# A change to a kernel

A Trainium2 kernel in raw Bass. Each change is traced through the code before it is run; then its result is given, and at the end why.

## The inputs

From the reference program:

~~~python
kernel_name = 'mk_recurrent_d2_jaxref_r8_f5b4fe'
~~~

The reference program's inputs, by name, type and shape:

~~~text
L0_attn_hidden_states: float32 [8, 256, 256]
L0_attn_Wq: float32 [3072, 256]
L0_attn_Wk: float32 [3072, 256]
L0_attn_Wv: float32 [2048, 256]
L0_attn_Wo: float32 [256, 2048]
L0_ffn_wq_gate: int32 [704, 256]
L0_ffn_s_gate: float32 [704]
L0_ffn_wq_up: int32 [704, 256]
L0_ffn_s_up: float32 [704]
L0_ffn_wq_down: int32 [256, 704]
L0_ffn_s_down: float32 [256]
L1_attn_w_qkv: float32 [768, 256]
L1_attn_q_norm_w: float32 [16]
L1_attn_k_norm_w: float32 [16]
L1_attn_w_proj: float32 [256, 256]
L1_attn_b_proj: float32 [256]
L1_ffn_router_w: float32 [8, 256]
L1_ffn_gate_w: float32 [8, 256, 176]
L1_ffn_up_w: float32 [8, 256, 176]
L1_ffn_down_w: float32 [8, 176, 256]
L1_ffn_s_gate_w: float32 [256, 352]
L1_ffn_s_gate_b: float32 [352]
L1_ffn_s_up_w: float32 [256, 352]
L1_ffn_s_up_b: float32 [352]
L1_ffn_s_down_w: float32 [352, 256]
L1_ffn_s_down_b: float32 [256]
~~~

## The kernel

This version passes the check below. Parts that the changes do not touch are left out, as marked.

~~~python
from contextlib import ExitStack
import math
import concourse.bass as bass
from concourse import mybir
F32 = mybir.dt.float32
F32R = mybir.dt.float32r
I32 = mybir.dt.int32
ALU = mybir.AluOpType
ACT = mybir.ActivationFunctionType
AX = mybir.AxisListType
P = 128
D = 256
KC = D // P
NTOK, SEQ, BATCH = 2048, 256, 8
NT = NTOK // P
STEP = 512
NSTEP = NTOK // STEP
# ... lines 18 to 25 left out
H1, D1 = 16, 16
# ... lines 27 to 36 left out
TB = SEQ // P
# ... lines 38 to 41 left out
NCHUNK, CHUNK = 10, 512
# ... lines 43 to 53 left out
class Names:
    def __init__(self, nc, ctx, prefix):
        self.nc, self.ctx, self.prefix = nc, ctx, prefix
    def sb(self, name, shape, dt=F32, shift=0):
        size = math.prod(shape[1:])
        whole = self.ctx.enter_context(self.nc.sbuf_tensor(self.prefix + name, [shape[0], -(-(size + shift) // LINE) * LINE], dt))
        flat = whole[:, shift:shift + size]
        if len(shape) == 2:
            return flat
        names = "abcdef"[:len(shape) - 1]
        return flat.rearrange(f"p ({' '.join(names)}) -> p {' '.join(names)}", **dict(zip(names[1:], shape[2:])))
    def ps(self, name, shape=(P, 512)):
        return self.ctx.enter_context(self.nc.psum_tensor(self.prefix + name, list(shape), F32))
    def sem(self, name):
        return self.ctx.enter_context(self.nc.semaphore(self.prefix + name))
# ... lines 69 to 72 left out
        self.ident = n.sb("ident", [P, P])
        self.nqk, self.bp, self.db = (n.sb(s, [P, D]) for s in ("nqk", "bp", "db"))
# ... lines 75 to 113 left out
def stage_first(nc, a, sh, s0, xn_dram, g_dram, wgu_dram, wd_dram, w1_dram, wp_dram):
# ... lines 115 to 117 left out
    NHID, NRAW, NSPLIT = 3, 4, 3
# ... lines 119 to 127 left out
    with ExitStack() as ctx:
        n = Names(nc, ctx, "f_")
        x, ident, xs = sh.x1, sh.ident, s0.xs
# ... lines 131 to 148 left out
        S = {s: n.sem(s) for s in ("ones_set", "table_set", "id_in", "own", "consts", "ve_ready", "rs_ready", "xn_ready", "turned", "xs_hi", "xs_lo",
                                   "scale_in", "sd_in", "padded", "w_hi", "w_lo", "d_hi", "d_lo", "nqk_raw", "up_full", "act_ready",
                                   "prod", "hid_hi", "hid_lo", "down_done", "y_ready", "y_act", "y_out",
                                   "const_in", "piece_hi", "piece_lo", "rw_hi", "const_done")}
# ... lines 153 to 156 left out
        def part(i, row, t):
# ... lines 158 to 169 left out
        with nc.Block() as block:
            @block.sync
            def _(sp):
# ... lines 173 to 199 left out
                sp.dma_start(ident[:, :], a["ident"]).then_inc(S["id_in"], 16)
# ... lines 201 to 209 left out
                sp.dma_start(sd[:, :], sd_in.rearrange("(o n) -> o n", o=1).broadcast_to([P, D])).then_inc(S["sd_in"], 16)
                for to, name in ((nw, "norm_w"), (sh.bp, "b_proj"), (sh.db, "down_b"), (sh.rank, "rank")):
                    sp.dma_start(to[:, :], a[name].broadcast_to([P, to.shape[1]])).then_inc(S["const_in"], 16)
                sp.dma_start(rr[:, :, :], a["router"].rearrange("(c p) e -> p c e", p=P)).then_inc(S["const_in"], 16)
                sp.dma_start(sh.bias[:, :, :], a["shared_bias"].rearrange("t p i -> p t i")).then_inc(S["const_in"], 16)
# ... lines 215 to 241 left out
            def _(pool):
# ... lines 243 to 250 left out
                for K in range(L):
# ... lines 252 to 258 left out
                    if K == 4:
                        pool.wait_ge(S["const_in"], 96)
                        pool.tensor_tensor(sh.nqk[:, :], nw[:, 0:D], nw[:, D:2 * D], ALU.mult).then_inc(S["nqk_raw"], 1)
                        pool.tensor_scalar(sh.bp[:, :], sh.bp[:, :], 0.5, None, ALU.mult).then_inc(S["const_done"], 1)
                        pool.wait_ge(S["nqk_raw"], 1)
                        pool.tensor_scalar(sh.nqk[:, :], sh.nqk[:, :], SCALE1, None, ALU.mult).then_inc(S["const_done"], 1)
            @block.scalar
            def _(act):
                def weights_hi(k):
                    for i in range(2):
                        if k == 0:
                            act.wait_ge(w_in[i], 16)
                        act.activation(part(i, w[i][:, 0, :], k), part(i, raw[i][:, :], k), ACT.Copy, bias=-128.0).then_inc(S["w_hi"], 1)
                def down_hi(k):
                    if k == 0:
                        act.wait_ge(w_in[2], 32)
                    act.activation(part(2, w[2][:, 0, :], k), part(2, raw[2][:, :], k), ACT.Copy, bias=-128.0).then_inc(S["d_hi"], 1)
# ... lines 276 to 295 left out
                for K in range(L):
# ... lines 297 to 319 left out
                    if K == 4:
                        act.wait_ge(S["const_in"], 96)
                        act.activation(sh.rw[:, 0, :, :], rr[:, :, :], ACT.Copy).then_inc(S["rw_hi"], 1)
                y_silu(NSTEP - 1)
            @block.vector
            def _(dve):
                steps = [0]
                def own(i):
                    steps[0] += 1
                    i.then_inc(S["own"], 1)
                    dve.wait_ge(S["own"], steps[0])
                def stats_x(si):
# ... lines 332 to 341 left out
                    dve.tensor_scalar(ve[:, :], mv[:, :, 1], LN_EPS, None, ALU.add).then_inc(S["ve_ready"], 1)
# ... lines 343 to 369 left out
                def y_sum(si):
# ... lines 371 to 375 left out
                    for i in range(2):
                        dve.tensor_tensor(y[:, si % 2, i, :].rearrange("p (t d) -> p t d", t=2), Y[i][:, :].rearrange("p (t d) -> p t d", t=2),
                                          sd[:, :].unsqueeze(1).broadcast_to([P, 2, D]), ALU.mult).then_inc(S["y_ready"], 1)
# ... lines 379 to 389 left out
                for K in range(L):
# ... lines 391 to 412 left out
                    if K == 5:
                        dve.wait_ge(S["rw_hi"], 1)
                        dve.tensor_tensor(sh.rw[:, 1, :, :], rr[:, :, :], sh.rw[:, 0, :, :], ALU.subtract).then_inc(S["const_done"], 1)
                        dve.tensor_scalar(sh.half_bias[:, :], sh.bias[:, :, 0], 0.5, None, ALU.mult).then_inc(S["const_done"], 1)
# ... lines 417 to 472 left out
def stage_attention0(nc, a, sh, s0, l1, xn_dram, g_dram, w1_dram, wp_dram, wgu_dram):
    UN = 2 * HG
    N = NST * UN
    NJ = 4
# ... lines 477 to 484 left out
        own = st if u < 5 else st + 1
        before = [(FIRST[u], own)] if 0 <= own < NST else []
        after = []
# ... lines 488 to 521 left out
    with ExitStack() as ctx:
        n_ = Names(nc, ctx, "a0_")
        weights, sacc = a["w0"], sh.x1
        ident, tab, wh, wl, xs = sh.ident, s0.tab, sh.wh, sh.wl, s0.xs
# ... lines 526 to 543 left out
        S = {s: n_.sem(s) for s in (
            "w_hi", "w_lo", "job_full", "job_free", "job_hi", "rot_add", "rot_hi", "rot_lo", "score_full",
            "max_ready", "exp_ready", "sum_inv", "norm_ready", "turn_full", "turn_hi", "turn_free", "pv_done", "out_hi",
            "out_free", "zeroed", "own", "half_ready", "gated", "merged")}
# ... lines 548 to 558 left out
        with nc.Block() as block:
            @block.sync
            def _(sp):
# ... lines 562 to 571 left out
                def stack_k(d, j):
# ... lines 573 to 575 left out
                    for part, copies in ((0, 2), (1, 1)):
                        for r in range(2):
                            for copy in range(copies):
                                at = HALF * (2 * copy + r)
                                sp.dma_start(sk[at:at + HALF, part, j, :].bitcast(F32),
                                             rot["k"][HALF * j:HALF * (j + 1), 2 * (1 - part) + r, :]).then_inc(kstack_in[j], 16)
                def stack_q(d, j):
# ... lines 583 to 585 left out
                    for part in range(2):
                        for r in range(2):
                            at = HALF * (2 * part + r)
                            sp.dma_start(sq[at:at + HALF, j, :].bitcast(F32),
                                         rot["q"][HALF * j:HALF * (j + 1), 2 * (1 - part) + r, :]).then_inc(qstack_in[j], 16)
# ... lines 591 to 602 left out
                for st in range(-1, NST - 1):
                    d = st + 1
                    base = (d // NSTEP - 1) * NCHUNK if d % NSTEP == 0 else (d // NSTEP) * NCHUNK
# ... lines 606 to 643 left out
            def _(pool):
                def rotate(d, q, i):
# ... lines 646 to 648 left out
                    pool.tensor_tensor(r[:, 1, :], r[:, 1, :], r[:, 3, :], ALU.add).then_inc(S["rot_add"], 1)
# ... lines 650 to 659 left out
                def merge(d, i):
# ... lines 661 to 668 left out
                    pool.tensor_tensor(acc, acc, xg[0], ALU.add).then_inc(S["merged"], 1)
# ... lines 670 to 742 left out
            def _(dve):
                dve.memset(sk[DR:P, 1, :, :].bitcast(F32), 0.0).then_inc(S["zeroed"], 1)
                def job_out(job):
                    name, d = job
                    bank, i = PJ[JOB[job] % NJ], int(name[-1])
                    if name[0] == "r":
                        q = name[1]
                        half = int(name[2])
# ... lines 751 to 760 left out
                    elif name[0] == "o":
# ... lines 762 to 764 left out
                        part = bank[:, :].rearrange("p (t d) -> p t d", t=2)
# ... lines 766 to 779 left out
                def own(i):
                    steps[0] += 1
                    i.then_inc(S["own"], 1)
                    dve.wait_ge(S["own"], steps[0])
                def stats_x(m):
# ... lines 785 to 787 left out
                    stats_rows(dve, own, l1, sacc[:, m * TB:(m + 1) * TB, :]).then_inc(l1.ve_ready, 1)
                def norm_x(m):
                    dve.wait_ge(l1.rs_ready, m + 1)
                    root_rows(dve, own, l1)
                    norm_rows(dve, l1, sacc[:, m * TB:(m + 1) * TB, :]).then_inc(l1.xn_ready, 1)
                def rotate(d, q, i):
# ... lines 794 to 796 left out
                    dve.tensor_tensor(r[:, 1, :], r[:, 1, :], r[:, 3, :], ALU.add).then_inc(S["rot_add"], 1)
# ... lines 798 to 936 left out
def stage_layer1(nc, sh, l1, wgu_dram, wd_dram, ct_dram, qs_dram, ks_dram, out):
    N = BATCH * H1
    L = MT * NSTEP
    NJ, NPS, NSTK, NGU, ND, NCB, NHID = 3, 1, 4, 3, 3, 3, 3
    PER_LOAD = 2
# ... lines 942 to 964 left out
    PIECES = [x for K in range(L + 2) for x in (("g", K), ("G", K), ("D0", K - 2), ("u", K), ("U", K), ("D1", K - 2))
# ... lines 966 to 977 left out
    for s in range(NSTEP):
        items = ITEMS[2 * H1 * s - 12]
# ... lines 980 to 988 left out
    SUM_AT = {AT["D1", MT * (s + 1) - 1] + 1: s for s in range(NSTEP)}
    MERGE_AT = {max(n + 2, 2 * H1 * (s + 1) + 6) + 2 * i: (s, i) for n, s in SUM_AT.items() for i in range(4)}
# ... lines 991 to 1006 left out
    CB_COUNT, at = [], [0] * NCB
    for j in range(ME * NSTEP):
        at[j % NCB] += 16 * len(experts(j % ME))
        CB_COUNT.append(at[j % NCB])
    with ExitStack() as ctx:
        n_ = Names(nc, ctx, "l1_")
        x1, ident, w, wp, pt, wgu, xt = sh.x1, sh.ident, l1.w, l1.wp, l1.pt, l1.wgu, l1.xt
        s1 = n_.sb("s1", [P, 2, TT, D])
        xs = n_.sb("xs", [P, 2, 2, KC, STEP], F32R)
        qk, sqr = n_.sb("qk", [P, TB, 2 * D]), n_.sb("sqr", [P, TB, 2 * D])
        ss, rq, tq, three_halves = (n_.sb(s, [P, 4 * H1]) for s in ("ss", "rq", "tq", "three_halves"))
        tqk = n_.sb("tqk", [P, 2, 2, 2, SEQ], F32R)
        zq, sk = n_.sb("zq", [P, 2, NSTK, SEQ], F32R), n_.sb("sk", [P, NSTK, SEQ], F32R, shift=OFF)
        vc = n_.sb("vc", [P, 2, TB, H1, D1], F32R)
        vp = n_.sb("vp", [P, TB, VG, VBLK], F32R, shift=OFF)
        pr = n_.sb("pr", [P, 3, 2, SEQ])
        ot = n_.sb("ot", [P, 2, VG, SEQ], F32R, shift=OFF)
# ... lines 1024 to 1040 left out
        zq_in, sk_in = ([n_.sem(f"{s}_in{i}") for i in range(NSTK // PER_LOAD)] for s in ("zq", "sk"))
        tqk_out = [n_.sem(f"tqk_out{i}") for i in range(2)]
        d_in, cb_in = ([n_.sem(f"{s}_in{i}") for i in range(3)] for s in ("d", "cb"))
        ct_stored = [n_.sem(f"ct_stored{i}") for i in range(2)]
        S = {s: n_.sem(s) for s in (
            "own", "consts", "zeroed", "vp_zeroed", "job_full", "xs_hi", "v_hi", "spread",
            "sq_ready", "ms_ready", "newton", "scaled", "weighted", "turned_hi",
            "score_full", "max_ready", "exp_ready", "sum_inv", "norm_ready", "turn_full", "turn_hi", "turn_free",
            "pv_done", "out_hi", "out_free", "tanh_ready", "gate_done", "cmul", "hid_hi", "hid_lo", "down_done",
            "lg_exp", "cm_ready", "y_ready", "y_tanh", "y_act", "gated", "merged", "last_merged", "stored")}
        def wait_free(engine, item):
            i = JOB[item]
            engine.wait_ge(job_free[i % NJ], i // NJ + 1)
        def wait_full(engine, item):
            engine.wait_ge(S["job_full"], JOB[item] + 1)
        def stack_of(i):
            return i % (NSTK // PER_LOAD)
        def bank_of(item):
            return PJ[JOB[item] % NJ] if item in JOB else None
        def free_of(item):
            return job_free[JOB[item] % NJ]
        def tokens(m, t):
            at = (m % 2) * SEQ + t * P
# ... lines 1064 to 1066 left out
        with nc.Block() as block:
            @block.sync
            def _(sp):
# ... lines 1070 to 1083 left out
                def load_cb(K):
# ... lines 1085 to 1087 left out
                        sp.wait_ge(S["cmul"], j - NCB + 1)
                    for e, lo, hi in experts(k - NSH):
                        sp.dma_start(cb[lo:hi, j % NCB, :], ct_dram[s % 2, e:e + 1, :].broadcast_to([hi - lo, STEP]))\
                          .then_inc(cb_in[j % NCB], 16)
                def store_stack(m, half):
# ... lines 1093 to 1099 stand in the diff
                    at = slice(pair % NSTK, pair % NSTK + PER_LOAD)
                    if p % 4 == 0:
                        sp.wait_ge(tqk_out[p // 4], 16 * 4 * (m + 1))
                    if pair >= NSTK:
                        sp.wait_ge(S["score_full"], 2 * (pair + PER_LOAD - NSTK))
# ... lines 1105 to 1112 stand in the diff
                def transfers(n):
                    m, u = n // H1 + 1, n % H1
                    if m < BATCH and u - 1 in X_AT(m):
                        store_stack(m, X_AT(m).index(u - 1))
                    if n % (2 * PER_LOAD) == 0 and 0 <= n // (2 * PER_LOAD) + 1 < N // (2 * PER_LOAD):
                        load_stack(n // (2 * PER_LOAD) + 1)
# ... lines 1119 to 1131 left out
                for K in range(L + 1):
# ... lines 1133 to 1135 left out
                    if K >= 1:
                        stack_until(AT["D1", K - 1 - ND] if K > ND else SLOTS[0])
# ... lines 1138 to 1150 left out
            def _(pool):
# ... lines 1152 to 1154 left out
                def root_rms(m, i):
# ... lines 1156 to 1158 left out
                    pool.tensor_tensor(tq[:, :], rq[:, :], rq[:, :], ALU.mult).then_inc(S["newton"], 1)
                    pool.wait_ge(S["newton"], k + 1)
                    pool.tensor_tensor(tq[:, :], tq[:, :], ss[:, :], ALU.mult).then_inc(S["newton"], 1)
                    pool.wait_ge(S["newton"], k + 2)
                    pool.tensor_tensor(tq[:, :], three_halves[:, :], tq[:, :], ALU.subtract).then_inc(S["newton"], 1)
                    pool.wait_ge(S["newton"], k + 3)
                    pool.tensor_tensor(rq[:, :], rq[:, :], tq[:, :], ALU.mult).then_inc(S["newton"], 1)
                    if i < 2:
                        pool.wait_ge(S["newton"], k + 4)
                def weigh(m):
                    pool.wait_ge(S["scaled"], m + 1)
                    pool.tensor_tensor(qk[:, :, 0:D], qk[:, :, 0:D], sh.nqk[:, :].unsqueeze(1).broadcast_to([P, TB, D]), ALU.mult)\
                        .then_inc(S["weighted"], 1)
                def spread(m, a):
                    if a == 0:
                        wait_free(pool, ("V", m))
                        pool.wait_ge(S["v_hi"], m + 1)
                    if m == 0 and a == 0:
                        pool.wait_ge(S["vp_zeroed"], 1)
                    if m >= 1:
                        pool.wait_ge(S["pv_done"], H1 * (m - 1) + 4 * a + 4)
                    for part in range(2):
                        to = vp[:, :, a, :].rearrange("p t (e w) -> p t e w", w=VSTRIDE)[:, :, :, part * D1:(part + 1) * D1]
                        i = pool.tensor_copy(to, vc[:, part, :, 4 * a:4 * a + 4, :])
                    i.then_inc(S["spread"], 1)
                def normalise(n):
                    pool.wait_ge(S["sum_inv"], n + 1)
                    e = pr[:, n % 3]
                    pool.tensor_tensor(e, e, ri[:, n % 3, :].unsqueeze(2).broadcast_to([P, 2, SEQ]), ALU.mult)\
# ... lines 1188 to 1201 left out
                def merge(s, i):
# ... lines 1203 to 1205 left out
                    pool.tensor_tensor(x1[:, at, :], x1[:, at, :], yy, ALU.add).then_inc(S["merged"], 1)
# ... lines 1207 to 1210 left out
                for n in SLOTS:
                    b, u = divmod(n, H1)
# ... lines 1213 to 1236 left out
            def _(act):
                def job_out(item):
                    name, m = item
                    bank = bank_of(item)
                    if name == "T":
                        wait_full(act, item)
                        act.activation(xs[:, m // 2 % 2, 0, :, (m % 2) * SEQ:(m % 2 + 1) * SEQ],
# ... lines 1244 to 1246 left out
                        if m >= 1:
                            act.wait_ge(S["spread"], VG * m)
                        act.activation(vc[:, 0].rearrange("p t h d -> p (t h d)"), bank[:, :], ACT.Copy).then_inc(S["v_hi"], 1)
                    elif name[0] == "Q":
                        wait_full(act, item)
                        if m >= 1:
                            act.wait_ge(S["ms_ready"], m)
                        act.activation(sqr[:, int(name[1]), :], bank[:, :], ACT.Square).then_inc(S["sq_ready"], 1)
                    elif name[0] == "X":
                        half = int(name[1])
                        wait_full(act, item)
                        if m >= 1:
                            act.wait_ge(tqk_out[half], 16 * 4 * m)
                        act.activation(tqk[:, half, :, 0, :], bank[:, :].rearrange("p (r n) -> p r n", r=2), ACT.Copy).then_inc(S["turned_hi"], 1)
                    elif name == "C":
# ... lines 1262 to 1264 left out
                        act.activation(ct[:, :], bank[0:E, :], ACT.Copy, scale=0.5).then_inc(free_of(item), 1)
                    elif name == "G":
# ... lines 1267 to 1272 left out
                        if is_shared(m):
# ... lines 1274 to 1276 left out
                            act.activation(gz[:, :], bank[:, :], ACT.Identity, bias=sh.half_bias[:, k:k + 1], scale=0.5)
                            act.activation(gt[:, m % 2, :], bank[:, :], ACT.Tanh, bias=sh.half_bias[:, k:k + 1], scale=0.5)\
                               .then_inc(free_of(item), 1)
                        else:
                            act.activation(gt[:, m % 2, :], bank[:, :], ACT.Tanh, scale=0.5).then_inc(S["tanh_ready"], 1)
                def exps(n):
# ... lines 1283 to 1285 left out
                    for t in range(2):
                        i = act.activation(pr[:, n % 3, t, :], PS[n % NPS][:, t * SEQ:(t + 1) * SEQ], ACT.Exp,
# ... lines 1288 to 1294 left out
                def out_hi(g):
# ... lines 1296 to 1298 left out
                    act.activation(ot[:, 0, g % VG, :], PO[:, 0:SEQ], ACT.Copy).then_inc(S["out_hi"], 1)
# ... lines 1300 to 1312 left out
                for n in SLOTS:
                    b, u = divmod(n, H1)
                    s, r = divmod(n + 12, 2 * H1)
# ... lines 1316 to 1334 left out
            def _(dve):
                steps = [0]
                def own(i):
                    steps[0] += 1
                    i.then_inc(S["own"], 1)
                    dve.wait_ge(S["own"], steps[0])
                def stats_x(m):
                    dve.wait_ge(l1.rs_ready, m)
                    stats_rows(dve, own, l1, x1[:, m * TB:(m + 1) * TB, :]).then_inc(l1.ve_ready, 1)
                def norm_x(m):
# ... lines 1345 to 1347 left out
                    norm_rows(dve, l1, x1[:, m * TB:(m + 1) * TB, :]).then_inc(l1.xn_ready, 1)
                def job_out(item):
                    name, m = item
                    bank = bank_of(item)
                    if name == "T":
                        at = slice((m % 2) * SEQ, (m % 2 + 1) * SEQ)
                        dve.wait_ge(S["xs_hi"], m + 1)
                        dve.tensor_tensor(xs[:, m // 2 % 2, 1, :, at], bank[:, :].rearrange("p (c n) -> p c n", c=KC),
                                          xs[:, m // 2 % 2, 0, :, at], ALU.subtract).then_inc(free_of(item), 1)
                    elif name == "V":
                        dve.wait_ge(S["v_hi"], m + 1)
                        dve.tensor_tensor(vc[:, 1].rearrange("p t h d -> p (t h d)"), bank[:, :],
                                          vc[:, 0].rearrange("p t h d -> p (t h d)"), ALU.subtract).then_inc(free_of(item), 1)
                    elif name[0] == "Q":
                        t = int(name[1])
                        dve.wait_ge(S["sq_ready"], m * TB + t + 1)
                        if m >= 1 and t == 0:
                            wait_full(dve, ("X1", m - 1))
                        dve.tensor_copy(qk[:, t, :], bank[:, :]).then_inc(free_of(item), 1)
                    elif name[0] == "X":
                        half = int(name[1])
                        dve.wait_ge(S["turned_hi"], 2 * m + half + 1)
                        dve.tensor_tensor(tqk[:, half, :, 1, :], bank[:, :].rearrange("p (r n) -> p r n", r=2),
                                          tqk[:, half, :, 0, :], ALU.subtract).then_inc(free_of(item), 1)
                    elif name[0] == "P":
                        t = int(name[1])
                        s = m // 2
# ... lines 1375 to 1377 left out
                        dve.scalar_tensor_tensor(out=s1[:, s % 2, 2 * (m % 2) + t, :], in0=bank[:, 0:D], scalar=0.5, in1=sh.bp[:, :],
                                                 op0=ALU.mult, op1=ALU.add).then_inc(free_of(item), 1)
                    elif name == "L":
# ... lines 1381 to 1383 left out
                        own(dve.tensor_tensor(lg[:, :, :], lg[:, :, :], logits[:, :, 0, :], ALU.add))
                        own(dve.tensor_reduce(m1[:, :], lg[:, :, :], AX.X, ALU.max))
                        dve.tensor_tensor(lg[:, :, :], lg[:, :, :], rows(m1[:, :]), ALU.subtract).then_inc(free_of(item), 1)
                    elif name == "G":
                        if is_shared(m):
# ... lines 1389 to 1391 left out
                            dve.scalar_tensor_tensor(out=ga[:, m % 2, :], in0=gt[:, m % 2, :], scalar=1.0, in1=gz[:, :],
                                                     op0=ALU.add, op1=ALU.mult).then_inc(S["gate_done"], 1)
                        else:
# ... lines 1395 to 1397 left out
                            dve.scalar_tensor_tensor(out=ga[:, m % 2, :], in0=gt[:, m % 2, :], scalar=1.0, in1=bank[:, :],
                                                     op0=ALU.add, op1=ALU.mult).then_inc(free_of(item), 1)
                    elif name == "U":
                        wait_full(dve, item)
                        if is_shared(m):
                            dve.wait_ge(S["gate_done"], shared_before(m) + 1)
                            dve.scalar_tensor_tensor(out=ga[:, m % 2, :], in0=bank[:, :], scalar=sh.bias[:, m % MT, 1:2],
                                                     in1=ga[:, m % 2, :], op0=ALU.add, op1=ALU.mult).then_inc(free_of(item), 1)
                        else:
                            wait_free(dve, ("G", m))
                            dve.tensor_tensor(ga[:, m % 2, :], ga[:, m % 2, :], bank[:, :], ALU.mult).then_inc(free_of(item), 1)
                def sum_squares(m):
                    dve.wait_ge(S["sq_ready"], (m + 1) * TB)
                    own(dve.tensor_reduce(ss[:, :].rearrange("p (g q) -> p g q", q=4), sqr[:, :, :].rearrange("p t (g d q) -> p (t g) q d", d=D1, q=4), AX.X, ALU.add))
                    own(dve.tensor_scalar(ss[:, :], ss[:, :], 0.5 / D1, RMS_EPS / 2, ALU.mult, ALU.add))
                    dve.tensor_scalar(rq[:, :].bitcast(I32), ss[:, :].bitcast(I32), -0.5, ROOT_BITS, ALU.mult, ALU.add)\
                       .then_inc(S["ms_ready"], 1)
                def scale_rows(m):
                    dve.wait_ge(S["newton"], 12 * (m + 1))
                    for name in ("Q0", "Q1"):
                        wait_free(dve, (name, m))
                    dve.tensor_tensor(qk[:, :, :].rearrange("p t (g d q) -> p (t g) d q", d=D1, q=4),
                                      qk[:, :, :].rearrange("p t (g d q) -> p (t g) d q", d=D1, q=4),
                                      rq[:, :].rearrange("p (g q) -> p g q", q=4).unsqueeze(2).broadcast_to([P, 16, D1, 4]), ALU.mult).then_inc(S["scaled"], 1)
                def rows(ap):
                    return ap.unsqueeze(2).broadcast_to([P, TT, E])
                ranks = sh.rank[:, :].unsqueeze(1).broadcast_to([P, TT, E])
                def routing(s, part):
                    if part == 0:
                        dve.wait_ge(S["lg_exp"], s + 1)
                        own(dve.tensor_reduce(m1[:, :], lg[:, :, :], AX.X, ALU.max))
                        own(dve.tensor_tensor(eq[:, :, :], lg[:, :, :], rows(m1[:, :]), ALU.is_equal))
                        own(dve.tensor_tensor(eq[:, :, :], eq[:, :, :], ranks, ALU.mult))
                        own(dve.tensor_reduce(m1[:, :], eq[:, :, :], AX.X, ALU.max))
                        own(dve.tensor_tensor(oh[:, :, :], eq[:, :, :], rows(m1[:, :]), ALU.is_equal))
                        own(dve.scalar_tensor_tensor(out=eq[:, :, :], in0=oh[:, :, :], scalar=-2.0, in1=lg[:, :, :],
                                                     op0=ALU.mult, op1=ALU.add))
                    elif part == 1:
                        own(dve.tensor_reduce(m1[:, :], eq[:, :, :], AX.X, ALU.max))
                        own(dve.tensor_tensor(eq[:, :, :], eq[:, :, :], rows(m1[:, :]), ALU.is_equal))
                        own(dve.tensor_tensor(eq[:, :, :], eq[:, :, :], ranks, ALU.mult))
                        own(dve.tensor_reduce(m1[:, :], eq[:, :, :], AX.X, ALU.max))
                        own(dve.tensor_tensor(oh2[:, :, :], eq[:, :, :], rows(m1[:, :]), ALU.is_equal))
                        own(dve.tensor_tensor(oh2[:, :, :], oh2[:, :, :], oh[:, :, :], ALU.add))
                    else:
                        own(dve.tensor_tensor(oh2[:, :, :], oh2[:, :, :], lg[:, :, :], ALU.mult))
                        own(dve.tensor_reduce(m1[:, :], oh2[:, :, :], AX.X, ALU.add))
# ... lines 1445 to 1448 left out
                def out_lo(g):
                    dve.wait_ge(S["out_hi"], g + 1)
                    dve.tensor_tensor(ot[:, 1, g % VG, :], PO[:, 0:SEQ], ot[:, 0, g % VG, :], ALU.subtract).then_inc(S["out_free"], 1)
                def y_sum(s):
                    for i in range(2):
# ... lines 1454 to 1456 left out
                        dve.tensor_tensor(y[:, i, :].rearrange("p (t d) -> p t d", t=2), Y[i][:, :].rearrange("p (t d) -> p t d", t=2),
                                          sh.db[:, :].unsqueeze(1).broadcast_to([P, 2, D]), ALU.add).then_inc(S["y_ready"], 1)
                def y_act(s):
                    for i in range(2):
                        dve.wait_ge(S["y_tanh"], 2 * s + i + 1)
                        dve.scalar_tensor_tensor(out=y[:, i, :], in0=yt[:, i, :], scalar=1.0, in1=y[:, i, :],
                                                 op0=ALU.add, op1=ALU.mult).then_inc(S["y_act"], 1)
                job_out(("T", 0))
                norm_x(1)
                for n in SLOTS:
                    b, u = divmod(n, H1)
# ... lines 1468 to 1470 left out
                    if 0 <= n + 1 < N:
                        dve.wait_ge(S["score_full"], n + 2)
                        dve.tensor_reduce(nb[:, (n + 1) % 3, :], PS[(n + 1) % NPS][:, :].rearrange("p (t k) -> p t k", t=2), AX.X,
# ... lines 1474 to 1489 left out
                    if b + 1 < BATCH:
                        if u == (4 if b < 0 else 2):
                            sum_squares(b + 1)
                        if u == 4 and b < 0:
                            dve.memset(zq[64:P, 0].bitcast(F32), 0.0).then_inc(S["zeroed"], 1)
                            dve.memset(zq[0:64, 1].bitcast(F32), 0.0).then_inc(S["zeroed"], 1)
# ... lines 1496 to 1514 left out
                dve.tensor_tensor(x1[:, last:, :], x1[:, last:, :], yy, ALU.add).then_inc(S["last_merged"], 1)
            @block.tensor
            def _(pe):
                def do_item(item):
                    name, m = item
                    if name[0] == "D":
                        half = int(name[1])
# ... lines 1522 to 1524 left out
                        if k == 0 and s >= 1:
                            pe.wait_ge(S["y_ready"], 2 * (s - 1) + half + 1)
                        wh, wl = (wd[:, m % ND, q, :] for q in range(2))
                        for tt in (2 * half, 2 * half + 1):
                            o = Y[half][:, (tt % 2) * D:(tt % 2 + 1) * D]
# ... lines 1530 to 1539 left out
                    if name == "T":
                        pe.wait_ge(l1.xn_ready, m + 1)
                        for c in range(KC):
                            for t in range(TB):
                                i = pe.transpose(bank[:, c * SEQ + t * P:c * SEQ + (t + 1) * P], xt[:, t, c * P:(c + 1) * P], ident[:, :])
# ... lines 1545 to 1550 left out
                    elif name == "V":
                        for t in range(TB):
                            for c in range(KC):
                                i = product(pe, bank[:, t * D:(t + 1) * D], [xs[:, m // 2 % 2, q, c, tokens(m, t)] for q in range(2)],
                                            [w[:, q, c, 2 * D:3 * D] for q in range(2)], c == 0, c == KC - 1)
                    elif name[0] == "X":
                        half = int(name[1])
                        pe.wait_ge(S["weighted"], m + 1)
                        for part in range(2):
                            for t in range(TB):
                                at = part * D + half * P
                                i = pe.transpose(bank[:, part * SEQ + t * P:part * SEQ + (t + 1) * P], qk[:, t, at:at + P], ident[:, :])
                    elif name[0] == "P":
                        t = int(name[1])
                        pe.wait_ge(S["out_free"], VG * (m + 1))
                        for a in range(VG):
                            i = product(pe, bank[:, 0:D], [ot[:, q, a, t * P:(t + 1) * P] for q in range(2)],
                                        [wp[:, q, a, :] for q in range(2)], a == 0, a == VG - 1)
                    elif name in "lL":
                        for j in range(2):
                            wait_free(pe, ("T", 2 * m + j))
                        for t in ((0, 1) if name == "l" else (2, 3)):
                            both = bank[:, t * 2 * E:(t + 1) * 2 * E]
                            for c in range(KC):
                                pe.matmul(both.rearrange("p (q e) -> p q e", q=2), xs[:, m % 2, 0, c, t * P:(t + 1) * P], sh.rw[:, :, c, :],
                                          start=(c == 0), stop=False, skip_group_check=True)
                            for c in range(KC):
                                i = pe.matmul(both[:, 0:E], xs[:, m % 2, 1, c, t * P:(t + 1) * P], sh.rw[:, 0, c, :],
                                              start=False, stop=(c == KC - 1), skip_group_check=True)
                    elif name == "C":
                        pe.wait_ge(S["cm_ready"], m + 1)
                        for t in range(TT):
                            i = pe.transpose(bank[0:E, t * P:(t + 1) * P], oh[:, t, :], ident[:, :])
# ... lines 1584 to 1596 left out
                def scores(n):
                    m, u = divmod(n, H1)
                    r = n // 2 % NSTK
                    if n >= NPS:
                        pe.wait_ge(S["exp_ready"], n - NPS + 1)
                    if n == 0:
                        pe.wait_ge(S["zeroed"], 2)
                    if u % (2 * PER_LOAD) == 0:
                        i = n // (2 * PER_LOAD)
                        pe.wait_ge(zq_in[stack_of(i)], 16 * 2 * (n // (2 * NSTK) + 1))
                        pe.wait_ge(sk_in[stack_of(i)], 16 * (n // (2 * NSTK) + 1))
                    for t in range(2):
                        i = pe.matmul(PS[n % NPS][:, t * SEQ:(t + 1) * SEQ], zq[:, u % 2, r, t * P:(t + 1) * P], sk[:, r, :],
                                      start=True, stop=True)
                    i.then_inc(S["score_full"], 1)
                def turn(n):
                    pe.wait_ge(S["norm_ready"], n + 1)
                    if n >= 1:
                        pe.wait_ge(S["turn_free"], n)
                    for kc in range(2):
                        for t in range(2):
                            i = pe.transpose(PT[:, kc * SEQ + t * P:kc * SEQ + (t + 1) * P], pr[:, n % 3, t, kc * P:(kc + 1) * P],
                                             ident[:, :])
                    i.then_inc(S["turn_full"], 1)
                def values(n):
                    m, u = divmod(n, H1)
# ... lines 1623 to 1628 left out
                    for kc in range(2):
                        for q in range(2):
                            i = pe.matmul(PO[:, 0:SEQ], vp[:, kc, a, e * P:(e + 1) * P], pt[:, n % 2, q, kc * SEQ:(kc + 1) * SEQ],
# ... lines 1632 to 1652 left out
def program(nc, a, out):
# ... lines 1654 to 1660 left out
    qs = nc.dram_tensor("qs_scratch", [2, 2, 2, D1, 2, 4, SEQ], F32, kind="Internal").ap()
    ks = nc.dram_tensor("ks_scratch", [2, 2, 2, 2, D1, 4, SEQ], F32, kind="Internal").ap()
    with ExitStack() as ctx:
        sh = Shared(nc, ctx)
        l1 = Shared1(nc, ctx, sh)
        with ExitStack() as ctx0:
            s0 = Shared0(nc, ctx0)
            stage_first(nc, a, sh, s0, xn0, g0, wgu, wd, w1, wp)
            stage_attention0(nc, a, sh, s0, l1, xn0, g0, w1, wp, wgu)
        stage_layer1(nc, sh, l1, wgu, wd, ct, qs, ks, out)
def tile_weights(gate, up, down):
    import numpy as np
    order = list(range(ME, MT)) + list(range(ME))
    pad = MT * P - MW
    gate, up = (np.pad(m, ((0, 0), (0, pad))).reshape(KC, P, MT, P) for m in (gate, up))
    down = np.pad(down, ((0, pad), (0, 0))).reshape(MT, P, D)
    tiles = [np.concatenate([m[c, :, t] for m in (gate, up) for c in range(KC)] + [down[t]], axis=1) for t in order]
    return np.stack(tiles)
def head_columns(w):
    import numpy as np
    qk = w[0:2 * D].reshape(2, 2, 4, 2, D1, D).transpose(0, 1, 3, 4, 2, 5).reshape(2 * D, D)
    return np.concatenate([qk, w[2 * D:]])
def proj_rows(w):
    import numpy as np
    rows = [[(VG * a + p // (2 * D1)) * D1 + p % D1 for p in range(P)] for a in range(VG)]
    return np.concatenate([w[r] for r in rows], axis=1)
def rope_tables():
    import numpy as np
    freq = (np.float32(1.0) / np.float32(10000.0) ** (np.arange(0, DR, 2, dtype=np.float32) / np.float32(DR))).astype(np.float32)
    angle = (np.arange(SEQ, dtype=np.float32)[None, :] * freq[:, None]).astype(np.float32)
    cos, sin = (np.tile(f(angle.astype(np.float64)), (HG, 1)) for f in (np.cos, np.sin))
    own = 1.0 / math.sqrt(DR)
    return np.ascontiguousarray(np.stack([cos * own, sin * own, cos, sin], axis=1).astype(np.float32))
def group_weights(wq, wk, wv, wo):
    import numpy as np
    def features(rows):
        return rows.T.reshape(KC, P, -1).transpose(1, 0, 2).reshape(P, -1)
    groups = []
    for g in range(NG):
        chunks = []
        for w in (wk, wq):
            rows = w[H * DN + g * HG * DR:H * DN + (g + 1) * HG * DR].reshape(HG, 2, HALF, D)
            chunks.append(np.concatenate([features(rows[:, r].reshape(HG * HALF, D)) for r in range(2)], axis=1))
        v = features(wv[g * HG * DV:(g + 1) * HG * DV])
        chunks += [v[:, :CHUNK], v[:, CHUNK:]]
        for pair in range(HG // 2):
            for w in (wq, wk):
                heads = [g * HG + 2 * pair + i for i in range(2)]
                chunks.append(np.concatenate([features(w[h * DN:(h + 1) * DN]) for h in heads], axis=1))
        o = wo[:, g * HG * DV:(g + 1) * HG * DV].T.reshape(HG, DV, D).transpose(1, 0, 2).reshape(P, -1)
        chunks += [o[:, :CHUNK], o[:, CHUNK:]]
        groups.append(np.stack(chunks))
    return np.ascontiguousarray(np.stack(groups))
def kernel(**inputs):
# ... lines 1715 to 1721 left out
    data = {
        "x": i["L0_attn_hidden_states"].reshape(NTOK, D),
        "ident": _np.eye(P, dtype=_np.float32),
# ... lines 1725 to 1727 left out
        "scale": scales[0:(HT - 1) * P].reshape(HT - 1, P, 2).transpose(1, 0, 2), "scale_rest": scales[(HT - 1) * P:],
        "sd": i["L0_ffn_s_down"],
        "w_qkv": head_columns(i["L1_attn_w_qkv"]).T, "w_proj": proj_rows(i["L1_attn_w_proj"].T),
        "norm_w": _np.concatenate([_np.tile(_np.repeat(i[f"L1_attn_{s}_norm_w"], 4), 4) for s in "qk"])[None],
        "b_proj": i["L1_attn_b_proj"][None],
        "router": i["L1_ffn_router_w"].T,
        "moe_w": tile_weights(
            _np.concatenate([i["L1_ffn_gate_w"].transpose(1, 0, 2).reshape(D, E * I1), i["L1_ffn_s_gate_w"]], axis=1),
# ... lines 1736 to 1750 left out
~~~

## The check

Each version is built for the chip and then run in the instruction-level simulator with its race detector on. The run must end, and the outputs must be finite and agree with the reference within bounds. A version can fail by a data race, a semaphore race, a deadlock, NaN or inf, wrong values, a read of memory that it has not written, or a refusal by the build. The simulator fills memory that was never written with NaN and refuses most reads of bytes that still belong to an earlier tile. The race detector takes semaphore waits and drains, with what follows from them, as order. Queue order serves between TensorE's matmuls and transposes, except in the row-tile case below; on another engine it does not order a compute instruction's write after an earlier compute instruction's read, whatever the distance. It also counts as data races, when nothing orders them, two engines on one PSUM bank and 32-partition quadrant, reads included; two matmuls from different row tiles of one tiling mode into one bank and quadrant; and two Pool instructions in which different Q7 cores both read or both write the same 16 partitions, the cores being counted from each operand's start partition. A wait on an engine's compute instruction covers its earlier compute instructions. Most reads of SBUF or PSUM bytes last written under another tensor's name are refused, padding included.

## Change 1, to the kernel above

~~~diff
--- before.py
+++ after.py
@@ -1093,7 +1093,8 @@
                     wait_free(sp, (f"X{half}", m))
                     for low in range(2):
                         sp.dma_start(qs_dram[m % 2, half, :, :, low].rearrange("h d p n -> (h d) p n"), tqk[:, half, 0, low, :].bitcast(F32))                           .then_inc(tqk_out[half], 16)
-                        sp.dma_start(ks_dram[m % 2, half, :, low].rearrange("h d p n -> h (d p) n"), tqk[:, half, 1, low, :].bitcast(F32))                           .then_inc(tqk_out[half], 16)
+                        sp.dma_start(ks_dram[m % 2, half, :, low].rearrange("h d p n -> (d p) h n"),
+                                      tqk[:, half, 1, low, :].bitcast(F32).rearrange("(h k) n -> k h n", h=2))                           .then_inc(tqk_out[half], 16)
                 def load_stack(i):
                     pair = i * PER_LOAD
                     m, p = divmod(pair, H1 // 2)
@@ -1105,8 +1106,8 @@
                     half, j = divmod(p, 4)
                     for h in range(2):
                         own = qs_dram[m % 2, half, h, :, :, j:j + PER_LOAD].rearrange("d c p n -> (d c) (p n)")
-                        sp.dma_start(zq[64 * h:64 * h + 64, h, at, :].bitcast(F32).rearrange("r p n -> r (p n)"),
-                                      own.unsqueeze(0).broadcast_to([2, 2 * D1, PER_LOAD * SEQ])).then_inc(zq_in[stack_of(i)], 16)
+                        sp.dma_start(zq[64 * h:64 * h + 64, h, at, :].bitcast(F32).rearrange("(c k) p n -> k c (p n)", c=2),
+                                      own.unsqueeze(1).broadcast_to([2 * D1, 2, PER_LOAD * SEQ])).then_inc(zq_in[stack_of(i)], 16)
                     own = ks_dram[m % 2, half, :, :, :, j:j + PER_LOAD].rearrange("h c d p n -> (h c d) (p n)")
                     sp.dma_start(sk[:, at, :].bitcast(F32).rearrange("r p n -> r (p n)"),
                                   own.unsqueeze(1).broadcast_to([4 * D1, 2, PER_LOAD * SEQ])).then_inc(sk_in[stack_of(i)], 16)
~~~

### Trace

1. Hunk 1 alters the `ks_dram` store in `store_stack`. The DRAM side becomes `(d p) h n`. The SBUF side becomes `tqk[:, half, 1, low, :]` viewed as `(h k) n -> k h n` with h=2. The increment stays 16 on `tqk_out[half]`. Hunk 2 alters the `zq` load in `load_stack`. The destination becomes `(c k) p n -> k c (p n)` with c=2, and the source broadcast moves from dim 0 to dim 1. The increment stays 16 on `zq_in[stack_of(i)]`.

2. Do the `ks` element orders still match? `ks_scratch` is `[2, 2, 2, 2, D1, 4, SEQ]`, so indexing leaves h, d, p, n = 2, 16, 4, 256. The d step is 1024 and the p step 256, so `(d p)` merges to 64 steps of 256. The h step is 2·16·4·256 = 32768. The new DRAM shape is [64, 2, 256]. The old pairing put tensor row 64h + k with (h, k), and the new one names the same pair. As index algebra the hunk changes nothing.

3. Do the `zq` orders match? For h=0 the destination is 64 partitions by 2 slots by 256, now [32, 2, 512]. `own` is (d c) = 32 rows of 512, and `unsqueeze(1).broadcast_to([32, 2, 512])` gives each row twice. Row 32c + k receives own row k, as `[2, 32, 512]` did before. The logical copy is the same again.

4. Do the semaphore counts hold? Per half, `low` runs over 2 values with one `qs` and one `ks` DMA each, so 4·16 = 64 per m, matching `sp.wait_ge(tqk_out[p // 4], 16 * 4 * (m + 1))`. `zq_in` gets 2·16 per load. At n=0 PE waits for 32. Stack 0 is used again at n=8, where n // 8 + 1 = 2 asks for 64. At the last group, n=124, i=31, the stack is 1 and the wait is 32·16 = 512, after 16 loads of that stack. No count moved.

5. Is the source reuse still guarded? ACT waits `tqk_out[half]` at 16·4·m before rewriting `tqk`, and the store follows `wait_free(sp, (f"X{half}", m))`. For tensor rows actually named by the logical view, those lines close the reuse.

6. What do the SBUF patterns mean to a DMA? `tqk` is `[P, 2, 2, 2, SEQ]`, a row of 2048 fp32 or 8192 bytes. The view `k h n` has dim 0 stepping one partition with count 64, and dim 1 stepping 64 whole partitions with count 2. The Trainium skill's page on DMA bandwidth and descriptors says that the DGE takes the partition from dim 0 only and applies later steps inside that partition's row, so such a pattern builds and runs but mis-addresses. The exemption for a destination walked through a DGE shape register is not visible here, and this side is a source.

7. First trip, half 0, low 0, m=0. For h=0 the source is partitions 0..63, bytes within the `tqk` row, which is correct. For h=1 the step is 64·8192 = 524288 bytes from the same partition's start. The SBUF page of the Trainium skill gives 224 KiB = 229376 active bytes per partition. The access starts far past the row and past the active memory, and partitions 64..127 are never read.

8. The second hunk has the same form. `zq` is `[P, 2, NSTK, SEQ]`, also 8192 bytes a row. Its c step is 32 partitions, 32·8192 = 262144 bytes, which again exceeds 229376. For h=0 only partitions 0..31 receive their copy, and 32..63 miss theirs. For h=1, starting at partition 64, partitions 96..127 miss theirs. Every middle load and the last, i=31, repeats this.

9. Could the merged or reordered view be normalised back to legal partition order? Dim 0 has step one row, dim 1 has step 64 or 32 rows and the run is contiguous. No printed line reorders these, and the explicit rearrangement puts the large partition step second. The old `zq` destination was plain 64 rows, and its extra dim of 2 lay only on the DRAM side, so it did not face this rule. The unchanged `sk` load likewise splits only its DRAM source.

10. Which failure is met first? Head blocks h=1 of the first `ks` store already address outside the tensor and outside the partition, before any `zq` load. A build refusal is possible, but the stated behaviour is that such a pattern builds. A flat reading in the simulator would pass, and an aliasing one would give wrong values. The forecast is an out-of-bounds access at the first `ks` store, certain on every schedule, with the `zq` load as a second fault of the same kind.

Verdict before the run: it reads memory that it has not written, or goes out of bounds (chance of passing: 23 in 100).

### Result

The version was refused by the build.

~~~text
AssertionError: Cannot rearrange SBTensorHandle or PSumTensorHandle across different partitions
  line 1138, in _: stack_until(AT["D1", K - 1 - ND] if K > ND else SLOTS[0])
  line 1131, in stack_until: transfers(due[0])
  line 1117, in transfers: store_stack(m, X_AT(m).index(u - 1))
  line 1097, in store_stack: tqk[:, half, 1, low, :].bitcast(F32).rearrange("(h k) n -> k h n", h=2))                           .then_inc(tqk_out[half], 16)
~~~

## Trying a fix

Step 6 found this: `rearrange("(h k) n -> k h n", h=2)` of `tqk` puts a 64-partition step behind dim 0, and the assertion refuses it; step 8 names the same slip in `zq`. Each partition block needs its own DMA, so waits become `16 * 6` and `16 * 4`.

~~~diff
--- before.py
+++ after.py
@@ -1094,6 +1094,7 @@
                     for low in range(2):
                         sp.dma_start(qs_dram[m % 2, half, :, :, low].rearrange("h d p n -> (h d) p n"), tqk[:, half, 0, low, :].bitcast(F32))                           .then_inc(tqk_out[half], 16)
-                        sp.dma_start(ks_dram[m % 2, half, :, low].rearrange("h d p n -> (d p) h n"),
-                                      tqk[:, half, 1, low, :].bitcast(F32).rearrange("(h k) n -> k h n", h=2))                           .then_inc(tqk_out[half], 16)
+                        for h in range(2):
+                            sp.dma_start(ks_dram[m % 2, half, h, low].rearrange("d p n -> (d p) n"),
+                                         tqk[64 * h:64 * h + 64, half, 1, low, :].bitcast(F32)).then_inc(tqk_out[half], 16)
                 def load_stack(i):
                     pair = i * PER_LOAD
@@ -1101,5 +1102,5 @@
                     at = slice(pair % NSTK, pair % NSTK + PER_LOAD)
                     if p % 4 == 0:
-                        sp.wait_ge(tqk_out[p // 4], 16 * 4 * (m + 1))
+                        sp.wait_ge(tqk_out[p // 4], 16 * 6 * (m + 1))
                     if pair >= NSTK:
                         sp.wait_ge(S["score_full"], 2 * (pair + PER_LOAD - NSTK))
@@ -1107,6 +1108,8 @@
                     for h in range(2):
                         own = qs_dram[m % 2, half, h, :, :, j:j + PER_LOAD].rearrange("d c p n -> (d c) (p n)")
-                        sp.dma_start(zq[64 * h:64 * h + 64, h, at, :].bitcast(F32).rearrange("(c k) p n -> k c (p n)", c=2),
-                                      own.unsqueeze(1).broadcast_to([2 * D1, 2, PER_LOAD * SEQ])).then_inc(zq_in[stack_of(i)], 16)
+                        for c in range(2):
+                            lo = 64 * h + 32 * c
+                            sp.dma_start(zq[lo:lo + 32, h, at, :].bitcast(F32).rearrange("r p n -> r (p n)"), own)\
+                              .then_inc(zq_in[stack_of(i)], 16)
                     own = ks_dram[m % 2, half, :, :, :, j:j + PER_LOAD].rearrange("h c d p n -> (h c d) (p n)")
                     sp.dma_start(sk[:, at, :].bitcast(F32).rearrange("r p n -> r (p n)"),
@@ -1258,5 +1261,5 @@
                         wait_full(act, item)
                         if m >= 1:
-                            act.wait_ge(tqk_out[half], 16 * 4 * m)
+                            act.wait_ge(tqk_out[half], 16 * 6 * m)
                         act.activation(tqk[:, half, :, 0, :], bank[:, :].rearrange("p (r n) -> p r n", r=2), ACT.Copy).then_inc(S["turned_hi"], 1)
                     elif name == "C":
@@ -1605,5 +1608,5 @@
                     if u % (2 * PER_LOAD) == 0:
                         i = n // (2 * PER_LOAD)
-                        pe.wait_ge(zq_in[stack_of(i)], 16 * 2 * (n // (2 * NSTK) + 1))
+                        pe.wait_ge(zq_in[stack_of(i)], 16 * 4 * (n // (2 * NSTK) + 1))
                         pe.wait_ge(sk_in[stack_of(i)], 16 * (n // (2 * NSTK) + 1))
                     for t in range(2):
~~~

Every SBUF side is now a plain partition slice, and the same rows reach the same places. The slowest dims stay 64 and 32, as the change wanted. Per half and m, `tqk_out` gains two `qs` and four `ks` increments of 16, 96 in all; `zq_in` gains 64 per load. All three printed waits follow. The risk is a left-out line that waits on either semaphore by the old count; the printed code suggests none, so passing is likely. Chance of passing: 88 in 100.

The patched version passed the check.

The run confirms that the split DMAs with the waits of `16 * 6` and `16 * 4` build and pass; the patched version was not run on a chip. The patch cures the fault for the check. It gives up the single-DMA form: six stores instead of four per half and `m`, four `zq` loads instead of two. That no left-out line waits by the old counts was a guess.

## Why change 1 failed

The rule comes from the builder's assertion: a `rearrange` of an `SBTensorHandle` or `PSumTensorHandle` may not split its partition axis and move a part of it to a later dimension. Before the change, the `tqk` slice was passed without a rearrange, and the `zq` pattern `"r p n -> r (p n)"` left the partition axis whole. The `zq` split would likely meet the same refusal, but no run reached it on its own.

On a chip. The build refuses this version, so no program exists and nothing reaches a chip.

The trace in hindsight. Steps 6 and 8 marked both offending operands correctly, and the strides of 524288 bytes in step 7 and 262144 bytes in step 8 recount correctly. Step 6 was wrong to conclude that such a pattern "builds and runs" here, and step 10 repeated it: "A build refusal is possible, but the stated behaviour is that such a pattern builds." The run shows a refusal at the `rearrange` call, while the kernel is being built.

Step 9 asked only whether the view might be normalised, not whether the `rearrange` call would accept it. The partition accesses listed in steps 7 and 8 therefore never occur, and "certain on every schedule" in step 10 is false. Step 10 did place the first fault rightly, at the first `ks` store.

The printed text gave a warning, though not of a refusal: both new patterns split the first, partition, axis of an SBUF slice, while the old `zq` pattern kept `r` whole and the old `tqk` slice had no rearrange. The patched version contains neither split.

To carry over. When a change adds a `rearrange` to an SBUF or PSUM operand, check whether it splits the partition axis and moves part of it to a later dimension. On an `SBTensorHandle` or `PSumTensorHandle` this builder refuses that call, so there a build refusal ranks before any mis-addressing.
